# A change to a kernel

A Trainium2 kernel in Tile for eight cores. Each change is traced through the code before it is run; then its result is given, and at the end why.

## The inputs

From the reference program:

~~~python
kernel_name = 'mk_adj_preln_d4_adj_r2_b913ac'
~~~

The reference program's inputs, by name, type and shape, before any split over the cores:

~~~text
x: bfloat16 [2048, 256]
adj: bfloat16 [2048, 2048]
L0_gnn_Wq: bfloat16 [256, 2048]
L0_gnn_Wk: bfloat16 [256, 2048]
L0_gnn_Wv: bfloat16 [256, 2048]
L0_gnn_Wout: bfloat16 [2048, 256]
L1_gnn_W1: bfloat16 [256, 64]
L1_gnn_W2: bfloat16 [64, 64]
L1_gnn_W3: bfloat16 [256, 64]
L1_gnn_U1: bfloat16 [2, 256, 256]
L1_gnn_U2: bfloat16 [2, 256, 256]
L1_gnn_U3: bfloat16 [2, 256, 256]
L1_gnn_gamma: bfloat16 [256]
L1_gnn_beta: bfloat16 [256]
L2_gnn_W: bfloat16 [256, 256]
L2_gnn_b: bfloat16 [256]
L3_gnn_weight: bfloat16 [256, 256]
~~~

## The kernel

This version passes the check below.

~~~python
from concourse import bass, mybir
from concourse.masks import make_identity
BF = mybir.dt.bfloat16
F32 = mybir.dt.float32
I32 = mybir.dt.int32
A = mybir.AluOpType
ACT = mybir.ActivationFunctionType
AX = mybir.AxisListType
G8 = [list(range(8))]
N_ITERS = 10
LOG2_RANGE = 14.35
DCOLS = 1312
SCORE_LIMIT = 60.0
EDGE_LIMIT = 10.0
def input_shard_spec():
    rows = (("core_a", "core_b", "hbm"), None)
    return {"x": rows, "L0_gnn_Wout": rows}
def kernel(tc, ins, outs):
    nc = tc.nc
    out = outs[0]
    V, S, P, T = nc.vector, nc.scalar, nc.gpsimd, nc.tensor
    def exchange(dst, src, **kw):
        with tc.collective(replica_groups=G8, shared_outs=[dst], sems=1) as cc:
            (recv,) = cc.sems
            inc = cc.remote_dma_broadcast_einops(dst, src, remote_sem=recv, **kw)
            cc.wait_inc(recv, inc, acquire=[dst])
    def gather(dst, src):
        exchange(dst, src, repeat="R p f -> S p R f")
    with tc.sbuf_pool(name="keep", bufs=1) as keep, tc.sbuf_pool(name="sm", bufs=4) as sm:
        pid = nc.sync.partition_id()
        x_sb = keep.tile([128, 2, 256], BF, name="x_sb")
        nc.sync.dma_start(out=x_sb[:], in_=ins["x"].rearrange("(t p) f -> p t f", p=128))
        W = {n: keep.tile([128, 2, 2048], BF, name=n) for n in ("Wq", "Wk", "Wv")}
        def load_w(n):
            nc.sync.dma_start(out=W[n][:], in_=ins["L0_gnn_" + n].rearrange("(k p) f -> p k f", p=128))
        adj_sb = keep.tile([128, 2, 2048], BF, name="adj_sb")
        load_w("Wq")
        load_w("Wk")
        nc.sync.dma_start(out=adj_sb[:], in_=ins["adj"][bass.ds(pid * 256, 256), :].rearrange("(t p) f -> p t f", p=128))
        load_w("Wv")
        def small(name, src):
            t_ = keep.tile(list(src.shape), BF, name=name)
            nc.sync.dma_start(out=t_[:], in_=src)
            return t_
        wout = small("wout", ins["L0_gnn_Wout"].rearrange("(k p) f -> p k f", p=128))
        w1 = small("w1", ins["L1_gnn_W1"].rearrange("(k p) f -> p k f", p=128))
        w2 = small("w2", ins["L1_gnn_W2"][:, :])
        w3d = keep.tile([128, 2, 2, 64], BF, name="w3d")
        for d in range(2):
            nc.sync.dma_start(out=w3d[:, :, d, :], in_=ins["L1_gnn_W3"].rearrange("(k p) f -> p k f", p=128))
        U = []
        for n in ("U1", "U2", "U3"):
            u = keep.tile([128, 2, 2, 256], BF, name=n)
            for k in range(2):
                nc.sync.dma_start(out=u[:, k], in_=ins["L1_gnn_" + n][:, k * 128:(k + 1) * 128, :].rearrange("s p f -> p s f"))
            U.append(u)
        l2w = small("l2w", ins["L2_gnn_W"].rearrange("(k p) f -> p k f", p=128))
        l3w = small("l3w", ins["L3_gnn_weight"].rearrange("(k p) f -> p k f", p=128))
        gam, bet, l2b = (small(n, ins[n].rearrange("(o f) -> o f", o=1).to_broadcast([128, 256]))
                         for n in ("L1_gnn_gamma", "L1_gnn_beta", "L2_gnn_b"))
        ident = keep.tile([128, 128], BF, name="ident")
        make_identity(nc, ident[:])
        ones = keep.tile([128, 1], BF, name="ones")
        V.memset(ones[:], 1.0)
        mhalf = keep.tile([128, 2], F32, name="mhalf")
        V.memset(mhalf[:], -0.5)
        gate = keep.tile([128, 128], BF, name="gate")
        V.memset(gate[:], 0.0)
        def stats(src):
            st = sm.tile([128, 6], F32, name="st")
            mv = sm.tile([128, 2], F32, name="mv")
            V.bn_stats(out=st[:], in_=src)
            V.bn_aggr(out=mv[:], in_=st[:])
            return mv
        def rstd_of(mv):
            rs = sm.tile([128, 1], F32, name="rs")
            P.tensor_scalar(out=rs[:], in0=mv[:, 1:2], scalar1=1e-5, scalar2=None, op0=A.add)
            P.tensor_tensor(out=rs[:], in0=rs[:], in1=mhalf[:, 0:1], op=A.pow)
            return rs
        def centre_relu(dst, src, mv):
            V.tensor_scalar(out=dst, in0=src, scalar1=mv[:, 0:1], scalar2=0.0, op0=A.subtract, op1=A.max)
        def ln_relu(dst, src):
            mv = stats(src)
            rs = rstd_of(mv)
            c = sm.tile([128, 256], F32, name="lnc", bufs=2)
            centre_relu(c[:], src, mv)
            V.tensor_scalar(out=dst, in0=c[:], scalar1=rs[:], scalar2=None, op0=A.mult)
        def transp(ps, src):
            for k in range(2):
                T.transpose(ps[:, k, :], src[:, k * 128:(k + 1) * 128], ident[:])
        psend = keep.tile([128, 2, 8, 256], BF, name="psend")
        precv = keep.tile([128, 2, 8, 256], BF, name="precv")
        adjT = keep.tile([128, 16, 256], BF, name="adjT")
        cs_send = keep.tile([128, 8, 3], F32, name="cs_send")
        cs_recv = keep.tile([128, 8, 3], F32, name="cs_recv")
        deg = keep.tile([128, 2], F32, name="deg")
        x1 = keep.tile([128, 2, 256], F32, name="x1")
        h1 = keep.tile([128, 2, 256], BF, name="h1")
        rx = keep.tile([128, 2, 8, 256], BF, name="rx")
        w12d = keep.tile([128, 2, 2, 64], BF, name="w12d")
        l2wT = keep.tile([128, 2, 256], BF, name="l2wT")
        with tc.sbuf_pool(name="att", bufs=1) as att, tc.sbuf_pool(name="attw", bufs=3) as attw, \
                tc.psum_pool(name="pst", bufs=2) as pst, tc.psum_pool(name="pacc", bufs=4) as pacc:
            g_own = att.tile([128, 2, 16, 128], BF, name="g_own")
            g_all = att.tile([128, 2, 8, 16, 128], BF, name="g_all")
            qT = att.tile([128, 2, 2048], BF, name="qT")
            kT = att.tile([128, 2, 2048], BF, name="kT")
            vT = att.tile([128, 2, 2048], BF, name="vT")
            vp = att.tile([128, 16, 258], BF, name="vp")
            V.memset(vp[:, :, 256:258], 1.0)
            manual = tc.manual_schedule(engines={mybir.EngineType.PE, mybir.EngineType.Activation, mybir.EngineType.DVE})
            manual.__enter__()
            zero = att.tile([128, 512], BF, name="zero")
            V.memset(zero[:], 0.0)
            ps = pst.tile([128, 512], F32, name="warm", tag="st")
            for _ in range(12):
                T.matmul(ps[:], lhsT=gate[:], rhs=zero[:], start=True, stop=True)
            h0 = keep.tile([128, 2, 256], BF, name="h0")
            hT = keep.tile([128, 2, 256], BF, name="hT")
            mvs = [stats(x_sb[:, t, :]) for t in range(2)]
            rss = [rstd_of(mv) for mv in mvs]
            cen = [sm.tile([128, 256], F32, name="lnc", bufs=2) for t in range(2)]
            for t in range(2):
                centre_relu(cen[t][:], x_sb[:, t, :], mvs[t])
            for t in range(2):
                V.tensor_scalar(out=h0[:, t, :], in0=cen[t][:], scalar1=rss[t][:], scalar2=None, op0=A.mult)
                ps = pacc.tile([128, 2, 128], BF, name="h0ps", tag="acc")
                transp(ps, h0[:, t, :])
                (V.tensor_copy if t else S.copy)(out=hT[:, :, t * 128:(t + 1) * 128], in_=ps[:])
            def project(name, dst, dc, jq, eng):
                ps = pst.tile([128, 4, 256], F32, name="qkv", tag="st")
                for jj in range(4):
                    j = jq * 4 + jj
                    for kc in range(2):
                        T.matmul(ps[:, jj, :], lhsT=W[name][:, kc, j * 256 + dc * 128: j * 256 + dc * 128 + 128],
                                 rhs=hT[:, kc, :], start=(kc == 0), stop=(kc == 1))
                eng(out=dst[:, dc, :].rearrange("d (i j) -> d j i", j=8)[:, jq * 4:jq * 4 + 4, :], in_=ps[:])
            def edges(t, mh):
                ps = pacc.tile([128, 8, 128], BF, name="adjps", tag="acc")
                for m in range(8):
                    mc = mh * 8 + m
                    T.transpose(ps[:, m, :], adj_sb[:, t, mc * 128:(mc + 1) * 128], ident[:])
                ga = adjT[:, mh * 8:(mh + 1) * 8, t * 128:(t + 1) * 128]
                ex = attw.tile([128, 8, 128], BF, name="ex", tag="es")
                S.activation(ex[:], ps[:], ACT.Exp, scale=2.0)
                V.tensor_copy(out=ga, in_=ps[:])
                msk = attw.tile([128, 8, 128], BF, name="msk", tag="eg")
                V.tensor_scalar(out=msk[:], in0=ga, scalar1=0.0, scalar2=None, op0=A.not_equal)
                gp = g_own[:, t, mh * 8:(mh + 1) * 8, :]
                V.tensor_tensor(out=gp, in0=ex[:], in1=msk[:], op=A.mult)
                exchange(g_all[:, t, :, mh * 8:(mh + 1) * 8, :], gp, repeat="R p m c -> S p R m c")
            vcopy, scopy = V.tensor_copy, S.copy
            for name, dst in (("Wq", qT), ("Wk", kT)):
                for i in range(4):
                    project(name, dst, i // 2, i % 2, (scopy, vcopy)[i % 2])
            for i in range(4):
                edges(i // 2, i % 2)
                project("Wv", vT, i // 2, i % 2, scopy)
            w1T = keep.tile([64, 256], BF, name="w1T")
            ps = pacc.tile([64, 2, 128], BF, name="w1ps", tag="acc")
            for k in range(2):
                T.transpose(ps[:, k, :], w1[:, k, :], ident[:])
            V.tensor_copy(out=w1T[:], in_=ps[:].rearrange("p k f -> p (k f)"))
            for t in range(2):
                ps = pacc.tile([128, 2, 128], BF, name="l2ps", tag="acc")
                transp(ps, l2w[:, t, :])
                V.tensor_copy(out=l2wT[:, :, t * 128:(t + 1) * 128], in_=ps[:])
            for mq in range(4):
                ps = pst.tile([128, 4, 256], F32, name="vps", tag="st")
                for mm in range(4):
                    mc = mq * 4 + mm
                    for dc in range(2):
                        T.matmul(ps[:, mm, :], lhsT=vT[:, dc, mc * 128:(mc + 1) * 128], rhs=wout[:, dc, :], start=(dc == 0), stop=(dc == 1))
                (scopy, vcopy)[mq % 2](out=vp[:, mq * 4:mq * 4 + 4, 0:256], in_=ps[:])
            ps = pacc.tile([128, 2, 64], F32, name="w12ps", tag="acc")
            for k in range(2):
                T.matmul(ps[:, k, :], lhsT=w1T[:, k * 128:(k + 1) * 128], rhs=w2[:], start=True, stop=True)
            for d in range(2):
                V.tensor_copy(out=w12d[:, :, d, :], in_=ps[:])
            parts = sm.tile([128, 8], F32, name="parts", bufs=1)
            cs = sm.tile([128, 16], F32, name="cs", bufs=1)
            deg4 = sm.tile([128, 2, 2], F32, name="deg4", bufs=1)
            def largest(i):
                V.tensor_reduce(out=parts[:, i:i + 1], in_=adj_sb[:, i // 2, i % 2 * 1024:i % 2 * 1024 + 1024], axis=AX.X, op=A.max, apply_absolute_value=True)
            def column_sums(i):
                V.tensor_reduce(out=cs[:, i * 4:i * 4 + 4], in_=adjT[:, i * 4:i * 4 + 4, :], axis=AX.X, op=A.add)
            def row_sums(t):
                for c in range(2):
                    V.tensor_scalar(out=vT[:, 0, 0:1024], in0=adj_sb[:, t, c * 1024:c * 1024 + 1024], scalar1=1.0, scalar2=0.0, op0=A.mult, op1=A.add, accum_out=deg4[:, t, c:c + 1])
            def send_sums():
                V.tensor_tensor(out=deg[:], in0=deg4[:, :, 0], in1=deg4[:, :, 1], op=A.add)
                V.tensor_reduce(out=parts[:, 4:5], in_=parts[:, 0:4], axis=AX.X, op=A.max)
                P.tensor_copy(out=cs_send[:, :, 0:2], in_=cs[:].rearrange("p (r t) -> p r t", t=2))
                P.tensor_copy(out=cs_send[:, :, 2], in_=parts[:, 4:5].to_broadcast([128, 8]))
                exchange(cs_recv[:], cs_send[:], rearrange="R p S t -> S p R t")
            bound = keep.tile([1, 4], F32, name="bound")
            flag = keep.tile([1, 1], I32, name="flag")
            def square(src, w, i):
                dc, c = i // 2, slice(i % 2 * 1024, i % 2 * 1024 + 1024)
                S.activation(w[:, dc, c], src[:, dc, c], ACT.Square)
            def fold(w, i):
                if i == 0:
                    V.tensor_tensor(out=w[:, 0, :], in0=w[:, 0, :], in1=w[:, 1, :], op=A.add)
                else:
                    for m in (1024, 512):
                        V.tensor_tensor(out=w[:, 0, 0:m], in0=w[:, 0, 0:m], in1=w[:, 0, m:2 * m], op=A.add)
            def score_bound():
                ps = pst.tile([1, 2, 512], F32, name="nrm", tag="st")
                for i, n in enumerate(("Wq", "Wk")):
                    T.matmul(ps[:, i, :], lhsT=ones[:], rhs=W[n][:, 0, 0:512], start=True, stop=True)
                V.tensor_reduce(out=bound[:, 0:2], in_=ps[:], axis=AX.X, op=A.max)
                am = sm.tile([128, 1], BF, name="amb")
                V.tensor_reduce(out=am[:], in_=cs_recv[:, :, 2], axis=AX.X, op=A.max)
                ps = pst.tile([1, 128], F32, name="amp", tag="st")
                T.matmul(ps[:], lhsT=am[:], rhs=ident[:], start=True, stop=True)
                V.tensor_reduce(out=bound[:, 2:3], in_=ps[:], axis=AX.X, op=A.max)
                V.tensor_tensor(out=bound[:, 3:4], in0=bound[:, 0:1], in1=bound[:, 1:2], op=A.mult)
                V.tensor_scalar(out=bound[:, 3:4], in0=bound[:, 3:4], scalar1=(16.0 * SCORE_LIMIT) ** 2, scalar2=None, op0=A.is_le)
                V.tensor_scalar(out=bound[:, 2:3], in0=bound[:, 2:3], scalar1=EDGE_LIMIT, scalar2=None, op0=A.is_le)
                V.tensor_tensor(out=bound[:, 3:4], in0=bound[:, 3:4], in1=bound[:, 2:3], op=A.mult)
                V.tensor_scalar(out=bound[:, 3:4], in0=bound[:, 3:4], scalar1=0.0, scalar2=None, op0=A.is_equal)
                V.tensor_copy(out=flag[:], in_=bound[:, 3:4])
                return nc.values_load(flag[0:1, 0:1], min_val=0, max_val=1)
            def normalise(acc, dst, on_act):
                rc = sm.tile([128, 1], F32, name="rc")
                V.tensor_scalar(out=rc[:], in0=acc[:, 256:257], scalar1=1e-30, scalar2=None, op0=A.max)
                V.reciprocal(out=rc[:], in_=rc[:])
                if on_act:
                    S.activation(dst, acc[:, 0:256], ACT.Copy, scale=rc[:])
                else:
                    V.tensor_scalar(out=dst, in0=acc[:, 0:256], scalar1=rc[:], scalar2=None, op0=A.mult)
            def scores(i):
                b, kp = i // 8, i % 8
                hf, r0 = b // 2, (b % 2) * 4
                st = pst.tile([128, 2, 512], F32, name="st", tag="st")
                for kk_ in range(2):
                    kc = kp * 2 + kk_
                    for dc in range(2):
                        T.matmul(st[:, kk_, :], lhsT=kT[:, dc, kc * 128:(kc + 1) * 128],
                                 rhs=qT[:, dc, :].rearrange("d (r h c) -> d h r c", h=2, c=128)[:, hf, r0:r0 + 4, :], start=(dc == 0), stop=(dc == 1))
                es = attw.tile([128, 2, 512], BF, name="es")
                S.activation(es[:], st[:], ACT.Exp, scale=1.0 / 16.0)
                eg = attw.tile([128, 2, 512], BF, name="eg")
                V.tensor_tensor(out=eg[:].rearrange("p k (r c) -> p k r c", r=4), in0=es[:].rearrange("p k (r c) -> p k r c", r=4),
                                in1=g_all[:, hf, r0:r0 + 4, kp * 2:kp * 2 + 2, :].rearrange("p r k c -> p k r c"), op=A.mult)
                return eg
            accs = {}
            def values(i, eg):
                b, kp = i // 8, i % 8
                hf, r0 = b // 2, (b % 2) * 4
                if kp == 0:
                    for q in range(4):
                        accs[q] = pacc.tile([128, 257], F32, name="acc", tag="acc")
                if kp < 7:
                    order = [(kk_, q) for kk_ in range(2) for q in range(4)]
                else:
                    order = [(kk_, q) for q in range(4) for kk_ in range(2)]
                for kk_, q in order:
                    kc = kp * 2 + kk_
                    T.matmul(accs[q][:], lhsT=eg[:, kk_, q * 128:(q + 1) * 128], rhs=vp[:, kc, 0:257], start=(kc == 0), stop=(kc == 15))
                    if kc == 15:
                        normalise(accs[q], psend[:, hf, r0 + q, :], q % 2)
            def exact(hf):
                for r in range(8):
                    arow, msk, prob, probT = (W[n][:, i, :] for n in ("Wq", "Wk") for i in range(2))
                    nc.sync.dma_start(out=arow, in_=ins["adj"][r * 256 + hf * 128:r * 256 + hf * 128 + 128, :])
                    V.tensor_scalar(out=msk, in0=arow, scalar1=0.0, scalar2=None, op0=A.not_equal)
                    q0 = r * 256 + hf * 128
                    sts = []
                    mx = sm.tile([128, 2], F32, name="mx")
                    for c in range(2):
                        st = pst.tile([128, 1024], F32, name="sx", tag="st")
                        cols = slice(c * 1024, c * 1024 + 1024)
                        for c2 in range(2):
                            for dc in range(2):
                                T.matmul(st[:, c2 * 512:(c2 + 1) * 512], lhsT=qT[:, dc, q0:q0 + 128],
                                         rhs=kT[:, dc, c * 1024 + c2 * 512:c * 1024 + c2 * 512 + 512], start=(dc == 0), stop=(dc == 1))
                        V.tensor_scalar(out=st[:], in0=st[:], scalar1=1.0 / 32.0, scalar2=None, op0=A.mult)
                        V.tensor_tensor(out=st[:], in0=st[:], in1=arow[:, cols], op=A.add)
                        V.tensor_scalar(out=st[:], in0=st[:], scalar1=2.0, scalar2=None, op0=A.mult)
                        V.tensor_tensor(out=st[:], in0=st[:], in1=msk[:, cols], op=A.mult)
                        V.tensor_scalar(out=prob[:, cols], in0=msk[:, cols], scalar1=-1.0, scalar2=1e6, op0=A.add, op1=A.mult)
                        V.tensor_tensor(out=st[:], in0=st[:], in1=prob[:, cols], op=A.add)
                        V.tensor_reduce(out=mx[:, c:c + 1], in_=st[:], axis=AX.X, op=A.max)
                        sts.append(st)
                    nm = sm.tile([128, 1], F32, name="nm")
                    V.tensor_reduce(out=nm[:], in_=mx[:], axis=AX.X, op=A.max, negate=True)
                    for c in range(2):
                        cols = slice(c * 1024, c * 1024 + 1024)
                        S.activation(prob[:, cols], sts[c][:], ACT.Exp, bias=nm[:])
                    V.tensor_tensor(out=prob, in0=prob, in1=msk, op=A.mult)
                    acc = pacc.tile([128, 257], F32, name="xacc", tag="acc")
                    for c in range(2):
                        ps = pst.tile([128, 8, 128], BF, name="xps", tag="st")
                        for k in range(8):
                            T.transpose(ps[:, k, :], prob[:, (c * 8 + k) * 128:(c * 8 + k + 1) * 128], ident[:])
                        V.tensor_copy(out=probT[:, c * 1024:(c + 1) * 1024], in_=ps[:].rearrange("p k q -> p (k q)"))
                    for kc in range(16):
                        T.matmul(acc[:], lhsT=probT[:, kc * 128:(kc + 1) * 128], rhs=vp[:, kc, 0:257], start=(kc == 0), stop=(kc == 15))
                    normalise(acc, psend[:, hf, r, :], False)
            unsafe = []
            rsr, csr, dis2, dis3 = (keep.tile([128, 2], F32, name=n) for n in ("rsr", "csr", "dis2", "dis3"))
            def node_scalars():
                rsum = sm.tile([128, 2], F32, name="rsum")
                V.tensor_scalar(out=rsum[:], in0=deg[:], scalar1=1.0, scalar2=None, op0=A.add)
                V.tensor_scalar(out=rsr[:], in0=rsum[:], scalar1=1e-12, scalar2=None, op0=A.max)
                V.reciprocal(out=rsr[:], in_=rsr[:])
                V.tensor_reduce(out=csr[:], in_=cs_recv[:, :, 0:2].rearrange("p r t -> p t r"), axis=AX.X, op=A.add)
                V.tensor_scalar(out=csr[:], in0=csr[:], scalar1=1.0, scalar2=1e-12, op0=A.add, op1=A.max)
                V.reciprocal(out=csr[:], in_=csr[:])
                V.tensor_scalar(out=dis2[:], in0=deg[:], scalar1=1e-8, scalar2=None, op0=A.add)
                P.tensor_tensor(out=dis2[:], in0=dis2[:], in1=mhalf[:], op=A.pow)
                z3 = sm.tile([128, 2], F32, name="z3")
                V.tensor_scalar(out=z3[:], in0=rsum[:], scalar1=0.0, scalar2=None, op0=A.is_equal)
                V.tensor_tensor(out=dis3[:], in0=rsum[:], in1=z3[:], op=A.add)
                P.tensor_tensor(out=dis3[:], in0=dis3[:], in1=mhalf[:], op=A.pow)
                V.tensor_scalar(out=z3[:], in0=z3[:], scalar1=-1.0, scalar2=1.0, op0=A.mult, op1=A.add)
                V.tensor_tensor(out=dis3[:], in0=dis3[:], in1=z3[:], op=A.mult)
            side = {}
            def during(i, f, *args):
                side.setdefault(i, []).append((f, args))
            for i in range(4):
                during(1 + i, square, qT, W["Wq"], i)
                during(5 + i, square, kT, W["Wk"], i)
                during(1 + i, largest, i)
                during(5 + i, column_sums, i)
            during(9, row_sums, 0)
            during(10, row_sums, 1)
            during(11, send_sums)
            for i in range(2):
                during(12 + i, fold, W["Wq"], i)
                during(14 + i, fold, W["Wk"], i)
            during(18, lambda: unsafe.append(score_bound()))
            during(20, node_scalars)
            egs = {0: scores(0), 1: scores(1)}
            for i in range(32):
                values(i, egs.pop(i))
                if i + 2 < 32:
                    egs[i + 2] = scores(i + 2)
                for f, args in side.get(i, ()):
                    f(*args)
            manual.__exit__(None, None, None)
            with tc.If(unsafe[0] > 0):
                exact(0)
                exact(1)
            for hf in range(2):
                exchange(precv[:, hf], psend[:, hf], rearrange="R p S f -> S p R f")
        with tc.sbuf_pool(name="l1", bufs=1) as l1, tc.psum_pool(name="pb", bufs=4) as pb:
            Zacc = l1.tile([128, 2, 256], F32, name="Zacc")
            TT = l1.tile([128, 2, 256], BF, name="TT")
            ys = l1.tile([128, 2, 512], BF, name="ys")
            recv1 = l1.tile([128, 2, 8, 512], BF, name="recv1")
            def warm(count):
                ps = pb.tile([128, 512], F32, name="warm", tag="b")
                for _ in range(count):
                    T.matmul(ps[:], lhsT=gate[:], rhs=W["Wq"][:, 0, 0:512], start=True, stop=True)
            kk = [l1.tile([128, 128], BF, name="kk%d" % i) for i in range(2)]
            rk = [l1.tile([128, 8, 128], BF, name="rk%d" % i) for i in range(2)]
            def transposed(src, name):
                ps = pb.tile([128, 2, 128], BF, name="tps", tag="b")
                transp(ps, src)
                dst = l1.tile([128, 2, 128], BF, name=name, tag=name, bufs=2)
                V.tensor_copy(out=dst[:], in_=ps[:])
                return dst
            def kq(srcT, t, step, q):
                ps = pb.tile([128, 2, 128], F32, name="kqps", tag="b")
                for i, w in ((1, w3d), (0, w12d)):
                    for kc in range(2):
                        T.matmul(ps[:, i, :], lhsT=w[:, kc].rearrange("p d f -> p (d f)"), rhs=srcT[:, kc, :], start=(kc == 0), stop=(kc == 1))
                half = slice(t * 64, t * 64 + 64)
                V.tensor_copy(out=kk[step][half, :], in_=ps[half, 1, :])
                gather(rk[step][half], kk[step][half])
                S.copy(out=q[:, t * 128:(t + 1) * 128], in_=ps[:, 0, :])
            def nucleus(q, rkey, rhs_of, filler, done):
                e = [l1.tile([128, 2048], BF, name="e%d" % n, tag="e%d" % n) for n in range(2)]
                jv = l1.tile([128, 2048], BF, name="jv", tag="jv")
                ja = l1.tile([128, 2048 - DCOLS], BF, name="ja", tag="ja")
                lg = {}
                for n in range(2):
                    for t in range(2):
                        lg[n, t] = pb.tile([128, 1024], F32, name="ps", tag="b")
                        for rh in range(2):
                            T.matmul(lg[n, t][:, rh * 512:(rh + 1) * 512], lhsT=q[t * 64:(t + 1) * 64, n * 128:(n + 1) * 128],
                                     rhs=rkey[t * 64:(t + 1) * 64, rh * 4:(rh + 1) * 4, :], start=True, stop=True)
                tt, thr = [None, None], [None, None]
                for n in range(2):
                    mx = sm.tile([128, 2], F32, name="mx")
                    for t in range(2):
                        V.tensor_reduce(out=mx[:, t:t + 1], in_=lg[n, t][:], axis=AX.X, op=A.max)
                    nm = sm.tile([128, 1], F32, name="nm")
                    V.tensor_reduce(out=nm[:], in_=mx[:], axis=AX.X, op=A.max, negate=True)
                    zz = sm.tile([128, 3], F32, name="zz")
                    for i, (c0, c1) in enumerate(((0, 1024), (1024, DCOLS), (DCOLS, 2048))):
                        S.activation(e[n][:, c0:c1], lg[n, min(i, 1)][:, c0 % 1024:(c1 - 1) % 1024 + 1], ACT.Exp, bias=nm[:], accum_out=zz[:, i:i + 1])
                    z = sm.tile([128, 1], F32, name="z")
                    V.tensor_reduce(out=z[:], in_=zz[:], axis=AX.X, op=A.add)
                    tt[n] = sm.tile([128, 1], F32, name="tt")
                    V.tensor_scalar(out=tt[n][:], in0=z[:], scalar1=0.0999 / 2048.0 * 2.0 ** (LOG2_RANGE / 2), scalar2=None, op0=A.mult)
                    thr[n] = sm.tile([128, 1], F32, name="thr")
                    V.scalar_tensor_tensor(out=thr[n][:], in0=z[:], scalar=0.9, in1=zz[:, 2:3], op0=A.mult, op1=A.subtract)
                W_ = float(2048 - DCOLS)
                st = {}
                def launch(n, k):
                    t = tt[n]
                    f, sg, h, c1, d, td = (sm.tile([128, 1], F32, name=nm_) for nm_ in ("f", "sg", "h", "c1", "d", "td"))
                    S.activation(ja[:], e[n][:, DCOLS:2048], ACT.Sign, bias=t[:], scale=-1.0, accum_out=sg[:])
                    S.activation(ja[:], e[n][:, DCOLS:2048], ACT.Relu, bias=t[:], scale=-1.0, accum_out=h[:])
                    V.scalar_tensor_tensor(out=jv[:, 0:DCOLS], in0=e[n][:, 0:DCOLS], scalar=t[:], in1=e[n][:, 0:DCOLS], op0=A.is_gt, op1=A.mult, accum_out=f[:])
                    up = 2.0 ** (LOG2_RANGE / 2 ** (k + 1)) if k < N_ITERS else 1.0
                    dn = 1.0 / up if k < N_ITERS else 2.0 ** (-LOG2_RANGE / 2 ** k)
                    P.tensor_scalar(out=d[:], in0=t[:], scalar1=up - dn, scalar2=None, op0=A.mult)
                    P.tensor_scalar(out=td[:], in0=t[:], scalar1=dn, scalar2=None, op0=A.mult)
                    P.tensor_scalar(out=c1[:], in0=sg[:], scalar1=W_, scalar2=t[:], op0=A.add, op1=A.mult)
                    P.tensor_scalar(out=c1[:], in0=c1[:], scalar1=0.5, scalar2=thr[n][:], op0=A.mult, op1=A.add)
                    st[n] = (f, h, c1, d, td)
                def update(n):
                    f, h, c1, d, td = st[n]
                    m = sm.tile([128, 1], F32, name="m")
                    V.scalar_tensor_tensor(out=m[:], in0=f[:], scalar=h[:], in1=c1[:], op0=A.add, op1=A.is_ge)
                    tt[n] = sm.tile([128, 1], F32, name="tt")
                    V.scalar_tensor_tensor(out=tt[n][:], in0=m[:], scalar=d[:], in1=td[:], op0=A.mult, op1=A.add)
                for k in range(1, N_ITERS + 1):
                    for n in range(2):
                        if k > 1:
                            update(n)
                        launch(n, k)
                    if k == 1:
                        filler()
                    if k == N_ITERS - 1:
                        P.tensor_copy(out=gate[:, 0:1], in_=tt[0][:])
                        warm(20)
                for n in range(2):
                    update(n)
                    em = l1.tile([128, 2048], BF, name="em%d" % n, tag="em%d" % n)
                    at = l1.tile([128, 16, 128], BF, name="at%d" % n, tag="at%d" % n)
                    for hh in range(2):
                        cs_ = slice(hh * 1024, hh * 1024 + 1024)
                        V.tensor_scalar(out=jv[:, cs_], in0=e[n][:, cs_], scalar1=tt[n][:], scalar2=None, op0=A.is_gt)
                        V.tensor_tensor(out=em[:, cs_], in0=e[n][:, cs_], in1=jv[:, cs_], op=A.mult)
                        ps = pb.tile([128, 8, 128], BF, name="ps", tag="b")
                        for c in range(8):
                            T.transpose(ps[:, c, :], em[:, (hh * 8 + c) * 128:(hh * 8 + c + 1) * 128], ident[:])
                        S.copy(out=at[:, hh * 8:hh * 8 + 4, :], in_=ps[:, 0:4, :])
                        if hh == 0:
                            S.copy(out=at[:, 4:8, :], in_=ps[:, 4:8, :])
                        else:
                            V.tensor_copy(out=at[:, 12:16, :], in_=ps[:, 4:8, :])
                    xo = pb.tile([128, 512], F32, name="ps", tag="b")
                    for c in range(16):
                        T.matmul(xo[:, 0:256], lhsT=at[:, c, :], rhs=rhs_of(c // 8, c % 8), start=(c == 0), stop=(c == 15))
                    for c in range(16):
                        T.matmul(xo[:, 256:257], lhsT=at[:, c, :], rhs=ones[:], start=(c == 0), stop=(c == 15))
                    mass = sm.tile([128, 1], F32, name="mass")
                    V.reciprocal(out=mass[:], in_=xo[:, 256:257])
                    done(n, xo[:, 0:256], mass)
            def spmm(rcv, own, w):
                pss = [pb.tile([128, w], F32, name="spmm", tag="b") for _ in range(2)]
                for t in range(2):
                    for n in range(2):
                        if t == 0 and own is not None:
                            T.matmul(pss[n][:], lhsT=ident[:], rhs=own(n), start=True, stop=False)
                        for r in range(8):
                            T.matmul(pss[n][:], lhsT=adjT[:, r * 2 + t, n * 128:(n + 1) * 128], rhs=rcv(t, r),
                                     start=(own is None and t == 0 and r == 0), stop=(t == 1 and r == 7))
                return pss
            q0 = l1.tile([128, 256], BF, name="q0")
            for t in range(2):
                ps = pb.tile([128, 256], F32, name="x1ps", tag="b")
                T.matmul(ps[:], lhsT=ident[:], rhs=x_sb[:, t, :], start=True, stop=False)
                for r in range(8):
                    T.matmul(ps[:], lhsT=ident[:], rhs=precv[:, t, r, :], start=False, stop=(r == 7))
                ln_relu(h1[:, t, :], ps[:])
                S.copy(out=x1[:, t, :], in_=ps[:])
                kq(transposed(h1[:, t, :], "hT0"), t, 0, q0)
            for t in range(2):
                gather(rx[:, t], h1[:, t, :])
            x1b = l1.tile([128, 2, 256], F32, name="x1b")
            def filler0():
                for n in range(2):
                    P.tensor_tensor(out=x1b[:, n, :], in0=x1[:, n, :], in1=bet[:], op=A.add)
                pss = spmm(lambda t, r: rx[:, t, r, :], lambda n: h1[:, n, :], 256)
                for n in range(2):
                    S.copy(out=TT[:, n, :], in_=pss[n][:])
                for n in range(2):
                    TTt = transposed(TT[:, n, :], "TTt")
                    for ui, sc in ((0, rsr), (1, csr)):
                        ps = pb.tile([128, 512], F32, name="ps", tag="b")
                        for kc in range(2):
                            T.matmul(ps[:], lhsT=TTt[:, kc, :], rhs=U[ui][:, kc].rearrange("p s f -> p (s f)"), start=(kc == 0), stop=(kc == 1))
                        S.activation(ys[:, n, ui * 256:(ui + 1) * 256], ps[:, 256:512], ACT.Copy, scale=sc[:, n:n + 1])
                        prev = h1 if ui == 0 else Zacc
                        V.scalar_tensor_tensor(out=Zacc[:, n, :], in0=ps[:, 0:256], scalar=sc[:, n:n + 1], in1=prev[:, n, :], op0=A.mult, op1=A.add)
                    gather(recv1[:, n], ys[:, n, :])
            def filler1():
                pss = spmm(lambda t, r: recv1[:, t, r, :], lambda n: ys[:, n, :], 512)
                for n in range(2):
                    for ui, sc in ((0, rsr), (1, csr)):
                        V.scalar_tensor_tensor(out=Zacc[:, n, :], in0=pss[n][:, ui * 256:(ui + 1) * 256], scalar=sc[:, n:n + 1], in1=Zacc[:, n, :], op0=A.mult, op1=A.add)
            xa1 = l1.tile([128, 2, 256], BF, name="xa1")
            q1 = l1.tile([128, 256], BF, name="q1")
            xu = l1.tile([128, 2, 256], BF, name="xu")
            rxu = l1.tile([128, 2, 8, 256], BF, name="rxu")
            def done0(n, xo, mass):
                V.tensor_scalar(out=xa1[:, n, :], in0=xo, scalar1=mass[:], scalar2=None, op0=A.mult)
                xT = transposed(xa1[:, n, :], "xT")
                kq(xT, n, 1, q1)
                ps = pb.tile([128, 512], F32, name="ps", tag="b")
                for kc in range(2):
                    T.matmul(ps[:], lhsT=xT[:, kc, :], rhs=U[2][:, kc].rearrange("p s f -> p (s f)"), start=(kc == 0), stop=(kc == 1))
                S.copy(out=xu[:, n, :], in_=ps[:, 256:512])
                gather(rxu[:, n], xu[:, n, :])
                V.tensor_tensor(out=Zacc[:, n, :], in0=ps[:, 0:256], in1=Zacc[:, n, :], op=A.add)
            nucleus(q0, rk[0], lambda t, r: rx[:, t, r, :], filler0, done0)
            Y = l1.tile([128, 2, 256], F32, name="Y")
            x2 = l1.tile([128, 2, 256], F32, name="x2")
            x2b = l1.tile([128, 2, 256], F32, name="x2b")
            x3 = l1.tile([128, 2, 256], F32, name="x3")
            x4 = l1.tile([128, 2, 256], BF, name="x4")
            snd = {i: l1.tile([128, 2, 256], BF, name="snd%d" % i) for i in (2, 3)}
            rcv = {i: l1.tile([128, 2, 8, 256], BF, name="rcv%d" % i) for i in (2, 3)}
            og = l1.tile([128, 2, 8, 256], BF, name="og")
            def conv(i, n, src, wT, dis):
                mv = stats(src)
                rs = rstd_of(mv)
                P.tensor_tensor(out=rs[:], in0=rs[:], in1=dis[:, n:n + 1], op=A.mult)
                c = l1.tile([128, 256], BF, name="c", tag="c", bufs=2)
                centre_relu(c[:], src, mv)
                cT = transposed(c, "cT")
                ps = pb.tile([128, 256], F32, name="ps", tag="b")
                for kc in range(2):
                    T.matmul(ps[:], lhsT=cT[:, kc, :], rhs=wT[:, kc, :], start=(kc == 0), stop=(kc == 1))
                V.tensor_scalar(out=snd[i][:, n, :], in0=ps[:], scalar1=rs[:], scalar2=None, op0=A.mult)
                gather(rcv[i][:, n], snd[i][:, n, :])
            def done1(n, xo, mass):
                V.scalar_tensor_tensor(out=Y[:, n, :], in0=xo, scalar=mass[:], in1=Zacc[:, n, :], op0=A.mult, op1=A.add)
                mv = stats(Y[:, n, :])
                rs = rstd_of(mv)
                V.scalar_tensor_tensor(out=Y[:, n, :], in0=Y[:, n, :], scalar=mv[:, 0:1], in1=gam[:], op0=A.subtract, op1=A.mult)
                V.scalar_tensor_tensor(out=x2[:, n, :], in0=Y[:, n, :], scalar=rs[:], in1=x1b[:, n, :], op0=A.mult, op1=A.add)
                conv(2, n, x2[:, n, :], l2wT, dis2)
                P.tensor_tensor(out=x2b[:, n, :], in0=x2[:, n, :], in1=l2b[:], op=A.add)
            nucleus(q1, rk[1], lambda t, r: rxu[:, t, r, :], filler1, done1)
            warm(10)
            pss = spmm(lambda t, r: rcv[2][:, t, r, :], None, 256)
            for n in range(2):
                V.scalar_tensor_tensor(out=x3[:, n, :], in0=pss[n][:], scalar=dis2[:, n:n + 1], in1=x2b[:, n, :], op0=A.mult, op1=A.add)
                conv(3, n, x3[:, n, :], l3w, dis3)
            warm(10)
            pss = spmm(lambda t, r: rcv[3][:, t, r, :], lambda n: snd[3][:, n, :], 256)
            for n in range(2):
                tmp = l1.tile([128, 256], F32, name="tmp3", tag="tmp3", bufs=2)
                V.tensor_scalar(out=tmp[:], in0=pss[n][:], scalar1=dis3[:, n:n + 1], scalar2=0.0, op0=A.mult, op1=A.max)
                V.tensor_tensor(out=x4[:, n, :], in0=tmp[:], in1=x3[:, n, :], op=A.add)
                gather(og[:, n], x4[:, n, :])
                nc.sync.dma_start(out=out.rearrange("(r t p) f -> t p r f", r=8, t=2)[n], in_=og[:, n])
~~~

## The check

Each version is built for the chip and then run in the instruction-level simulator with its race detector on. The run must end, and the outputs must be finite and agree with the reference within bounds. A version can fail by a data race, a semaphore race, a deadlock, NaN or inf, wrong values, a read of memory that it has not written, or a refusal by the build. The simulator fills memory that was never written with NaN and refuses most reads of bytes that still belong to an earlier tile. Tile gives a tile its slot at its first write; tiles of one tag take their slots in the order in which the code first writes them, while other ready work may be reordered; a deadlock over slots is found when the kernel is built.

## Change 1, to the kernel above

~~~diff
--- before.py
+++ after.py
@@ -135,16 +135,18 @@
                         T.matmul(ps[:, jj, :], lhsT=W[name][:, kc, j * 256 + dc * 128: j * 256 + dc * 128 + 128],
                                  rhs=hT[:, kc, :], start=(kc == 0), stop=(kc == 1))
                 eng(out=dst[:, dc, :].rearrange("d (i j) -> d j i", j=8)[:, jq * 4:jq * 4 + 4, :], in_=ps[:])
-            def edges(t, mh):
+            def turn(t, mh):
                 ps = pacc.tile([128, 8, 128], BF, name="adjps", tag="acc")
                 for m in range(8):
                     mc = mh * 8 + m
                     T.transpose(ps[:, m, :], adj_sb[:, t, mc * 128:(mc + 1) * 128], ident[:])
+                V.tensor_copy(out=adjT[:, mh * 8:(mh + 1) * 8, t * 128:(t + 1) * 128], in_=ps[:])
+                return ps[:]
+            def edges(t, mh, src=None):
                 ga = adjT[:, mh * 8:(mh + 1) * 8, t * 128:(t + 1) * 128]
-                ex = attw.tile([128, 8, 128], BF, name="ex", tag="es")
-                S.activation(ex[:], ps[:], ACT.Exp, scale=2.0)
-                V.tensor_copy(out=ga, in_=ps[:])
-                msk = attw.tile([128, 8, 128], BF, name="msk", tag="eg")
+                ex = attw.tile([128, 8, 128], BF, name="ex", bufs=1)
+                S.activation(ex[:], ga if src is None else src, ACT.Exp, scale=2.0)
+                msk = attw.tile([128, 8, 128], BF, name="msk", bufs=1)
                 V.tensor_scalar(out=msk[:], in0=ga, scalar1=0.0, scalar2=None, op0=A.not_equal)
                 gp = g_own[:, t, mh * 8:(mh + 1) * 8, :]
                 V.tensor_tensor(out=gp, in0=ex[:], in1=msk[:], op=A.mult)
@@ -154,7 +156,9 @@
                 for i in range(4):
                     project(name, dst, i // 2, i % 2, (scopy, vcopy)[i % 2])
             for i in range(4):
-                edges(i // 2, i % 2)
+                src = turn(i // 2, i % 2)
+                if i < 2:
+                    edges(i // 2, i % 2, src)
                 project("Wv", vT, i // 2, i % 2, scopy)
             w1T = keep.tile([64, 256], BF, name="w1T")
             ps = pacc.tile([64, 2, 128], BF, name="w1ps", tag="acc")
@@ -178,6 +182,7 @@
             for d in range(2):
                 V.tensor_copy(out=w12d[:, :, d, :], in_=ps[:])
             parts = sm.tile([128, 8], F32, name="parts", bufs=1)
+            bad = sm.tile([128, 1], BF, name="bad", bufs=1)
             cs = sm.tile([128, 16], F32, name="cs", bufs=1)
             deg4 = sm.tile([128, 2, 2], F32, name="deg4", bufs=1)
             def largest(i):
@@ -205,22 +210,22 @@
                     for m in (1024, 512):
                         V.tensor_tensor(out=w[:, 0, 0:m], in0=w[:, 0, 0:m], in1=w[:, 0, m:2 * m], op=A.add)
             def score_bound():
+                V.tensor_tensor(out=W["Wq"][:, 0, 0:1], in0=W["Wq"][:, 0, 0:1], in1=W["Wq"][:, 0, 511:512], op=A.add)
+                am = sm.tile([128, 1], F32, name="am1")
+                V.tensor_reduce(out=am[:], in_=cs_recv[:, :, 2], axis=AX.X, op=A.max)
+                V.tensor_scalar(out=bad[:], in0=am[:], scalar1=EDGE_LIMIT, scalar2=0.0, op0=A.is_le, op1=A.is_equal)
                 ps = pst.tile([1, 2, 512], F32, name="nrm", tag="st")
-                for i, n in enumerate(("Wq", "Wk")):
-                    T.matmul(ps[:, i, :], lhsT=ones[:], rhs=W[n][:, 0, 0:512], start=True, stop=True)
-                V.tensor_reduce(out=bound[:, 0:2], in_=ps[:], axis=AX.X, op=A.max)
-                am = sm.tile([128, 1], BF, name="amb")
-                V.tensor_reduce(out=am[:], in_=cs_recv[:, :, 2], axis=AX.X, op=A.max)
-                ps = pst.tile([1, 128], F32, name="amp", tag="st")
-                T.matmul(ps[:], lhsT=am[:], rhs=ident[:], start=True, stop=True)
-                V.tensor_reduce(out=bound[:, 2:3], in_=ps[:], axis=AX.X, op=A.max)
+                T.matmul(ps[:, 0, 0:511], lhsT=ones[:], rhs=W["Wq"][:, 0, 0:511], start=True, stop=True)
+                T.matmul(ps[:, 0, 511:512], lhsT=ones[:], rhs=bad[:], start=True, stop=True)
+                T.matmul(ps[:, 1, :], lhsT=ones[:], rhs=W["Wk"][:, 0, 0:512], start=True, stop=True)
+                V.tensor_copy(out=bound[:, 2:3], in_=ps[:, 0, 511:512])
+                V.tensor_reduce(out=bound[:, 0:1], in_=ps[:, 0, 0:511], axis=AX.X, op=A.max)
+                V.tensor_reduce(out=bound[:, 1:2], in_=ps[:, 1, :], axis=AX.X, op=A.max)
+            def score_flag():
                 V.tensor_tensor(out=bound[:, 3:4], in0=bound[:, 0:1], in1=bound[:, 1:2], op=A.mult)
                 V.tensor_scalar(out=bound[:, 3:4], in0=bound[:, 3:4], scalar1=(16.0 * SCORE_LIMIT) ** 2, scalar2=None, op0=A.is_le)
-                V.tensor_scalar(out=bound[:, 2:3], in0=bound[:, 2:3], scalar1=EDGE_LIMIT, scalar2=None, op0=A.is_le)
-                V.tensor_tensor(out=bound[:, 3:4], in0=bound[:, 3:4], in1=bound[:, 2:3], op=A.mult)
-                V.tensor_scalar(out=bound[:, 3:4], in0=bound[:, 3:4], scalar1=0.0, scalar2=None, op0=A.is_equal)
-                V.tensor_copy(out=flag[:], in_=bound[:, 3:4])
-                return nc.values_load(flag[0:1, 0:1], min_val=0, max_val=1)
+                V.scalar_tensor_tensor(out=bound[:, 3:4], in0=bound[:, 2:3], scalar=0.0, in1=bound[:, 3:4], op0=A.is_equal, op1=A.mult)
+                V.tensor_scalar(out=flag[:], in0=bound[:, 3:4], scalar1=0.0, scalar2=None, op0=A.is_equal)
             def normalise(acc, dst, on_act):
                 rc = sm.tile([128, 1], F32, name="rc")
                 V.tensor_scalar(out=rc[:], in0=acc[:, 256:257], scalar1=1e-30, scalar2=None, op0=A.max)
@@ -245,6 +250,14 @@
                                 in1=g_all[:, hf, r0:r0 + 4, kp * 2:kp * 2 + 2, :].rearrange("p r k c -> p k r c"), op=A.mult)
                 return eg
             accs = {}
+            raw = att.tile([128, 4, 257], F32, name="raw")
+            def finish(b):
+                hf, r0 = b // 2, (b % 2) * 4
+                rc = sm.tile([128, 4], F32, name="rc4")
+                V.tensor_scalar(out=rc[:], in0=raw[:, :, 256], scalar1=1e-30, scalar2=None, op0=A.max)
+                V.reciprocal(out=rc[:], in_=rc[:])
+                for q in range(4):
+                    P.tensor_scalar(out=psend[:, hf, r0 + q, :], in0=raw[:, q, 0:256], scalar1=rc[:, q:q + 1], scalar2=None, op0=A.mult)
             def values(i, eg):
                 b, kp = i // 8, i % 8
                 hf, r0 = b // 2, (b % 2) * 4
@@ -258,8 +271,10 @@
                 for kk_, q in order:
                     kc = kp * 2 + kk_
                     T.matmul(accs[q][:], lhsT=eg[:, kk_, q * 128:(q + 1) * 128], rhs=vp[:, kc, 0:257], start=(kc == 0), stop=(kc == 15))
-                    if kc == 15:
+                    if kc == 15 and b == 3:
                         normalise(accs[q], psend[:, hf, r0 + q, :], q % 2)
+                    elif kc == 15:
+                        (S.copy if q % 2 else V.tensor_copy)(out=raw[:, q, :], in_=accs[q][:])
             def exact(hf):
                 for r in range(8):
                     arow, msk, prob, probT = (W[n][:, i, :] for n in ("Wq", "Wk") for i in range(2))
@@ -298,7 +313,6 @@
                     for kc in range(16):
                         T.matmul(acc[:], lhsT=probT[:, kc * 128:(kc + 1) * 128], rhs=vp[:, kc, 0:257], start=(kc == 0), stop=(kc == 15))
                     normalise(acc, psend[:, hf, r, :], False)
-            unsafe = []
             rsr, csr, dis2, dis3 = (keep.tile([128, 2], F32, name=n) for n in ("rsr", "csr", "dis2", "dis3"))
             def node_scalars():
                 rsum = sm.tile([128, 2], F32, name="rsum")
@@ -319,19 +333,24 @@
             side = {}
             def during(i, f, *args):
                 side.setdefault(i, []).append((f, args))
+            for i in range(2):
+                during(i, edges, 1, i)
             for i in range(4):
-                during(1 + i, square, qT, W["Wq"], i)
-                during(5 + i, square, kT, W["Wk"], i)
-                during(1 + i, largest, i)
-                during(5 + i, column_sums, i)
-            during(9, row_sums, 0)
-            during(10, row_sums, 1)
-            during(11, send_sums)
+                during(2 + i, square, qT, W["Wq"], i)
+                during((6, 9, 10, 11)[i], square, kT, W["Wk"], i)
+                during(2 + i, largest, i)
+                during((6, 9, 10, 11)[i], column_sums, i)
+            during(12, row_sums, 0)
+            during(13, row_sums, 1)
+            during(14, send_sums)
             for i in range(2):
-                during(12 + i, fold, W["Wq"], i)
-                during(14 + i, fold, W["Wk"], i)
-            during(18, lambda: unsafe.append(score_bound()))
-            during(20, node_scalars)
+                during(17 + i, fold, W["Wq"], i)
+                during(19 + i, fold, W["Wk"], i)
+            during(21, score_bound)
+            during(22, score_flag)
+            during(25, node_scalars)
+            for b in range(3):
+                during(8 * b + 8, finish, b)
             egs = {0: scores(0), 1: scores(1)}
             for i in range(32):
                 values(i, egs.pop(i))
@@ -340,7 +359,8 @@
                 for f, args in side.get(i, ()):
                     f(*args)
             manual.__exit__(None, None, None)
-            with tc.If(unsafe[0] > 0):
+            unsafe = nc.values_load(flag[0:1, 0:1], min_val=0, max_val=1)
+            with tc.If(unsafe > 0):
                 exact(0)
                 exact(1)
             for hf in range(2):
~~~

### Trace

**Step 1. Hunks.**
- `edges` splits: `turn` transposes into a `pacc` bank and copies to `adjT`; `edges` makes `ex` and `msk`, which leave the shared tags "es"/"eg" for own tags with `bufs=1` in `attw`.
- The loop of four calls `turn` four times and `edges` for i=0,1 only.
- `bad` [128,1] BF is new in `sm`.
- `score_bound` folds column 511 into column 0, and puts the edge verdict in PSUM column 511; `score_flag` is split off and writes `flag`.
- `raw` [128,4,257] F32 is new in `att`; `finish` uses `rc4` and GpSimd multiplies into `psend`.
- `values` normalises at once only for b=3, else copies `accs[q]` to `raw`.
- `unsafe = []` goes; the side schedule moves; `values_load` moves behind `manual.__exit__`.

**Step 2. `turn` and `edges`.** Does `src` stay valid? `return ps[:]` is read by `S.activation(ex[:], ...)` directly afterwards, before the next `pacc` tile is requested, and Tile's release depends on all accessors. DVE and ScalarE both read that bank; a same-bank pair of two engines is serialised by Tile. For i=2,3 the input is `ga` in SBUF, written by `turn` before the side work. `adjT` was already filled in bfloat16, so the Exp input has the same bits.

**Step 3. Is the second half of `g_all` there in time?** `during(i, edges, 1, i)` runs at trips 0 and 1. `scores(i)` with i=0..15 has b=0,1, hf=0, which needs only t=0. The first hf=1 read is `scores(16)`, issued after `values(14)`. The `edges(1, 1)` call at trip 1 precedes it in code, so the receive wait with `acquire=[dst]` is known to the reader. The order holds. `ex` is rewritten at trip 1 after the DVE multiply of trip 0, a tracked reuse.

**Step 4. `raw` and `finish`.** Trip 7 (kp=7, b=0) writes `raw[:, q, :]`, q=0..3, all 257 columns. `finish(0)` runs at trip 8; the next `raw` write is at trip 15. Then `finish(1)` at 16, writes at 23, `finish(2)` at 24. Trip 31 has b=3 and uses `normalise`. All 16 `psend` slots are covered: b=0 gives hf 0, r 0..3; b=1 r 4..7; b=2 hf 1, r 0..3; b=3 r 4..7. GpSimd reads `raw` and `rc`, both SBUF, so its lack of a PSUM port is not touched. `raw[:, q, :]` is copied by ScalarE or VectorE, which may read PSUM.

**Step 5. `score_bound`.** Are the sources complete? Squares of Wq run at 2..5, of Wk at 6, 9, 10, 11; folds at 17..20; the bound at 21. `send_sums` at 14 follows `largest` (2..5), `column_sums` (6..11) and `row_sums` (12, 13). In PSUM, `ps[:, 0, 0:511]` and `ps[:, 0, 511:512]` share a bank, both with `start=True`. The Trainium skill's page on PSUM says that `first_mm` clears bits, not data, over the bank; nothing accumulates later, so the 511 values stay. `nrm` is 2×512×4 = 4096 bytes, two banks, as before. Column 511 of the folded squares goes into column 0, so the maximum can only rise: a conservative bound.

**Step 6. Flag logic.** `bad` is 1 when the maximum is not at most 10. `bound[:, 2]` counts bad partitions; `scalar_tensor_tensor` gives (count == 0) × (product in limit); `flag` = (that == 0). So 0 means safe, as before. `flag` is written at trip 22, and `values_load` stands later in code, so the tracked dependency orders it. `exact` is reached only under that value, and its DMA into `W` follows the bound's reads.

**Step 7. Space.** Growth is `ex` 2048 + `msk` 2048 + `raw` 4112 + small tiles. Per partition, padded to 32 bytes, is there room while `keep`, `sm`, `att` and `attw` are open together?
- `keep`: x_sb 1024; three W 24576; adj_sb 8192; wout 1024; w1 256; w2 128; w3d 512; U 6144; l2w, l3w 2048; gam, bet, l2b 1536; ident, ones, mhalf, gate 576; psend, precv, adjT 24576; cs_send, cs_recv, deg 224; x1 2048; h1 1024; rx 8192; w12d 512; l2wT 1024; h0, hT 2048; w1T 512; bound, flag 64; four scalars 128. Weight widths follow from their uses. Sum 86368.
- `sm`: 19 tags at four slots of 32 bytes besides st, mv and rs: with these, `lnc` 2048, parts, cs, deg4, `bad`, `rc4` and `am1`, the sum is about 5024; before, 4864.
- `att`: g_own 8192; g_all 2·8·16·128·2 = 65536; qT, kT, vT 24576; vp 8256; zero 1024 = 107584 before. With `raw` at 4128: 111712.
- `attw`: `es` 3×2048 + `eg` 3×2048 = 12288 before; with `ex` and `msk`: 16384.

Before: 86368 + 4864 + 107584 + 12288 = 211104. After: 86368 + 5024 + 111712 + 16384 = 219488.

**Step 8. The limit.** The Trainium skill's page on SBUF gives 224 KiB active, less 16 KiB descriptor scratch, about 208 KiB usable, or 212992 bytes. The passing code fits with less than 2 KiB to spare; the new total is over by more than 6 KiB. The tag count in `sm` in Step 7 is loose, so it is rechecked: rc, mx, nm, rsum, z3, zz, z, tt, thr, f, sg, h, c1, d, td, m, mass and the bound's tile make 18 tags, not 19, which is the 2304 bytes already in the sum. Even with all of `sm` left out, 214464 exceeds 212992.

Could the pools overlap? `psend` and `adjT` live past `att`, and `keep` encloses it. `precv` and `rx` are first written later, but a `bufs=1` tag owns its slot in its pool. `l1` opens only after `att` closes and does not add here.

**Step 9. Weighing.** The data flow traced in Steps 2 to 6 shows no unordered access. The space sum exceeds the usable SBUF by over 6 KiB, and that is met at build, before any run. What remains open is whether the builder reserves the full 16 KiB scratch; against 229376 bytes it would fit. The forecast is a build refusal for lack of space. If it fits, the riskiest access is the `raw` reuse, closed by `during(8 * b + 8, finish, b)`.

Verdict before the run: the build refuses it (chance of passing: 40 in 100).

### Result

The version was refused by the build.

~~~text
ValueError: Not enough space for pool "attw" with 16 kb per partition, max_allocated=0 in MemoryType.SB. There was 9.5 kb per partition left
Pool allocated at kernel.py:102
~~~

## Trying a fix

Steps 7 and 8 found it: 16 kb for "attw" is their 16384, against 9.5 kb left. About 6.5 kb must be freed during attention. `rx`, 8192 bytes in `keep`, is first used in the `l1` block; moving it there keeps every buffer of the change.

~~~diff
--- before.py
+++ after.py
@@ -97,5 +97,4 @@
         x1 = keep.tile([128, 2, 256], F32, name="x1")
         h1 = keep.tile([128, 2, 256], BF, name="h1")
-        rx = keep.tile([128, 2, 8, 256], BF, name="rx")
         w12d = keep.tile([128, 2, 2, 64], BF, name="w12d")
         l2wT = keep.tile([128, 2, 256], BF, name="l2wT")
@@ -371,4 +370,5 @@
             ys = l1.tile([128, 2, 512], BF, name="ys")
             recv1 = l1.tile([128, 2, 8, 512], BF, name="recv1")
+            rx = l1.tile([128, 2, 8, 256], BF, name="rx")
             def warm(count):
                 ps = pb.tile([128, 512], F32, name="warm", tag="b")
~~~

Freeing 8 kb leaves about 17.5 kb for the 16 kb pool. The `l1` pool grows from about 112576 to 120768 bytes, but `keep` shrinks equally, so that phase's total stays near 204000, below 212992. The new risk is that peers write `rx` over former attention bytes; `rk` and `recv1` already do so through the same `gather`. A fault in the rescheduled attention could still show, which holds the chance below certainty. Chance of passing: 86 in 100.

The patched version passed the check.

The run confirms that 8192 bytes taken from `keep` are enough, and the rest of change 1 passes with them; it was not run on a chip. The patch cures the fault for the check: during attention less memory is asked for. It gives up a slot of its own for `rx`, whose first write must now wait for the last use of the earlier tiles on its bytes. `x1` and `h1`, also used in the `l1` block only, could move likewise.

## Why change 1 failed

Pools that are open together must fit in one partition; the message shows that rule. The limit is the usable size that the Trainium skill's page on SBUF gives. Before the change, `ex` and `msk` borrowed the slots of "es" and "eg", and accumulators were normalised straight out of PSUM, so the first step took no slots of its own and the second no staging tile.

On a chip. The build refuses this version, so no program exists and nothing reaches a chip.

The trace in hindsight. The forecast was right, and by the true cause; Steps 7 and 8 decided it. The pool sums recount as written.

Step 8 is false in its tag count: "18 tags, not 19, which is the 2304 bytes already in the sum". Its list omits `rc4`. Step 7's 19 is right with `rc4` and `am1`, which it names a second time, counted among them: 19 × 128 = 2432 bytes, and that is what the sum of 5024 contains. Step 8's "`psend` and `adjT` live past `att`" holds by use for `adjT` only: the last use of `psend`, the exchange into `precv`, stands inside the `att` block. Its slot still counts, because `keep` is open.

The result settles Step 9's doubt "whether the builder reserves the full 16 KiB scratch": had it not, 219488 would have fitted in 229376. The 160 bytes between the computed remainder of 9888 and 9.5 KiB are not explained by the printed lines. The refused version never ran, so it did not test Steps 2 to 6; the patched version, which leaves the lines they trace as they were, passed, in line with their finding of no unordered access.

To carry over. When a change gives tiles that shared a tag their own tags, or adds a staging tile, in a kernel close to the SBUF limit, add up in bytes all pools open at that point against about 212,800. A tile used only in a later phase still counts while its enclosing pool is open.
